# Second-half activation copies moved to VectorE, a ready semaphore per token half, and a reordered, piece-by-piece down projection

A Trainium2 kernel in raw Bass, reviewed for correctness before it was run.

## The reference

~~~python
import numpy as np
import jax
import jax.numpy as jnp
def _softmax(x, axis=-1):
    return jax.nn.softmax(x, axis=axis)
def _gelu(x):
    return jax.nn.gelu(x, approximate=True)
def _silu(x):
    return jax.nn.silu(x)
def _sigmoid(x):
    return jax.nn.sigmoid(x)
def _layernorm(x, axis=-1, eps=1e-05):
    m = jnp.mean(x, axis=axis, keepdims=True)
    v = jnp.var(x, axis=axis, keepdims=True)
    return (x - m) / jnp.sqrt(v + eps)
def _scatter_add(tgt, idx, src, axis=0):
    return tgt.at[idx].add(src)
def _segment_sum(src, seg, n):
    return jax.ops.segment_sum(src, seg, n)
kernel_name = 'mk_flamingo_gated_d1_seqx_r4_b92c81'
def setup_inputs(seed: int=0):
    np.random.seed(seed)
    _w = jnp.asarray
    def _rec_inputs():
        import jax
        import jax.numpy as jnp
        _rk = jax.random.key(seed)
        x = -0.0002928 + 1 * jax.random.normal(jax.random.fold_in(_rk, 1), (2, 1024, 256), jnp.float32)
        _lenS = 1024 - jax.random.randint(jax.random.fold_in(_rk, 7), (2,), 0, max(1, 1024 // 4) + 1, jnp.int32)
        _lenS2 = 77 - jax.random.randint(jax.random.fold_in(_rk, 8), (2,), 0, max(1, 77 // 4) + 1, jnp.int32)
        _ctx_1024P = jax.random.normal(jax.random.fold_in(_rk, 11), (2, 16, 256), jnp.float32)
        _ctx_1024c = jax.random.dirichlet(jax.random.fold_in(_rk, 511), 0.3 * jnp.ones((16,), jnp.float32), (2, 77))
        _ctx_1024t = jnp.einsum('bsk,bkd->bsd', _ctx_1024c, _ctx_1024P)
        _ctx_1024t = _ctx_1024t * jax.lax.rsqrt(jnp.mean(jnp.square(_ctx_1024t)) + 1e-12) * 0.953939
        ctx_1024 = 4.13588e-05 + 0.999923 * (_ctx_1024t + 0.3 * jax.random.normal(jax.random.fold_in(_rk, 611), (2, 77, 256), jnp.float32))
        _g = jax.random.normal(jax.random.fold_in(_rk, 9001), (2, 1), jnp.float32)
        _g = jnp.sign(_g) * jnp.maximum(jnp.abs(_g), 1.0) + (_g == 0) * 1.0
        g_xattn = _g[0]
        g_ffn = _g[1]
        return (x, ctx_1024, g_xattn, g_ffn)
    x, ctx_1024, g_xattn, g_ffn = _rec_inputs()
    def _L0_xattn_setup():
        import jax, jax.numpy as jnp
        import numpy as np
        DIM = 256
        NUM_HEADS = 16
        DIM_HEAD = 64
        INNER = NUM_HEADS * DIM_HEAD
        SCALE = DIM_HEAD ** (-0.5)
        def _layernorm(x, gamma, beta, eps=1e-05):
            mu = jnp.mean(x, axis=-1, keepdims=True)
            var = jnp.mean(jnp.square(x - mu), axis=-1, keepdims=True)
            return (x - mu) * jax.lax.rsqrt(var + eps) * gamma + beta
        key = jax.random.key(seed)
        ks = jax.random.split(key, 8)
        B, SQ, SK = (2, 512, 1024)
        x = jax.random.normal(ks[0], (B, SQ, DIM), dtype=jnp.float32)
        context = jax.random.normal(ks[1], (B, SK, DIM), dtype=jnp.float32)
        ln_gamma = jnp.ones((DIM,), jnp.float32)
        ln_beta = jnp.zeros((DIM,), jnp.float32)
        w_q = jax.random.normal(ks[2], (DIM, INNER), dtype=jnp.float32) / np.sqrt(DIM)
        w_kv = jax.random.normal(ks[3], (DIM, 2 * INNER), dtype=jnp.float32) / np.sqrt(DIM)
        w_out = jax.random.normal(ks[4], (INNER, DIM), dtype=jnp.float32) / np.sqrt(INNER)
        b_out = jnp.zeros((DIM,), jnp.float32)
        gate = jnp.array([0.5], jnp.float32)
        return {'x': x, 'context': context, 'ln_gamma': ln_gamma, 'ln_beta': ln_beta, 'w_q': w_q, 'w_kv': w_kv, 'w_out': w_out, 'b_out': b_out, 'gate': gate}
    _L0_xattn_all = _L0_xattn_setup()
    _L0_xattn_in = {k: v for k, v in _L0_xattn_all.items() if k in ('ln_gamma', 'ln_beta', 'w_q', 'w_kv', 'w_out', 'b_out', 'gate')}
    del _L0_xattn_all
    def _L0_ffn_setup():
        import jax, jax.numpy as jnp
        import numpy as np
        QMAX = 127.0
        def _ste_round(v):
            return v + jax.lax.stop_gradient(jnp.round(v) - v)
        def _act_fake_quant(x, clip_factor):
            scale = jax.nn.sigmoid(clip_factor) * jnp.max(jnp.abs(x)) / QMAX
            return jnp.clip(_ste_round(x / scale), -QMAX - 1.0, QMAX) * scale
        def _weight_fake_quant(w):
            scale = jnp.max(jnp.abs(w), axis=1, keepdims=True) / QMAX
            return jnp.clip(_ste_round(w / scale), -QMAX - 1.0, QMAX) * scale
        key = jax.random.key(seed)
        k1, k2, k3, k4 = jax.random.split(key, 4)
        B, S, H, I = (8, 2048, 256, 704)
        return {'x': jax.random.normal(k1, (B, S, H), dtype=jnp.float32), 'clip_x': jnp.full((1,), 4.0, dtype=jnp.float32), 'clip_down': jnp.full((1,), 4.0, dtype=jnp.float32), 'w_gate': jax.random.normal(k2, (I, H), dtype=jnp.float32) * 0.02, 'w_up': jax.random.normal(k3, (I, H), dtype=jnp.float32) * 0.02, 'w_down': jax.random.normal(k4, (H, I), dtype=jnp.float32) * 0.02}
    _L0_ffn_all = _L0_ffn_setup()
    _L0_ffn_in = {k: v for k, v in _L0_ffn_all.items() if k in ('clip_x', 'clip_down', 'w_gate', 'w_up', 'w_down')}
    del _L0_ffn_all
    return {'x': x, 'ctx_1024': ctx_1024, 'g_xattn': g_xattn, 'g_ffn': g_ffn, 'L0_xattn_ln_gamma': _L0_xattn_in['ln_gamma'], 'L0_xattn_ln_beta': _L0_xattn_in['ln_beta'], 'L0_xattn_w_q': _L0_xattn_in['w_q'], 'L0_xattn_w_kv': _L0_xattn_in['w_kv'], 'L0_xattn_w_out': _L0_xattn_in['w_out'], 'L0_xattn_b_out': _L0_xattn_in['b_out'], 'L0_xattn_gate': _L0_xattn_in['gate'], 'L0_ffn_clip_x': _L0_ffn_in['clip_x'], 'L0_ffn_clip_down': _L0_ffn_in['clip_down'], 'L0_ffn_w_gate': _L0_ffn_in['w_gate'], 'L0_ffn_w_up': _L0_ffn_in['w_up'], 'L0_ffn_w_down': _L0_ffn_in['w_down']}
def reference(x, ctx_1024, g_xattn, g_ffn, L0_xattn_ln_gamma, L0_xattn_ln_beta, L0_xattn_w_q, L0_xattn_w_kv, L0_xattn_w_out, L0_xattn_b_out, L0_xattn_gate, L0_ffn_clip_x, L0_ffn_clip_down, L0_ffn_w_gate, L0_ffn_w_up, L0_ffn_w_down):
    import jax
    import jax.numpy as jnp
    def _L0_xattn_ref(x, context, ln_gamma, ln_beta, w_q, w_kv, w_out, b_out, gate):
        import jax, jax.numpy as jnp
        import numpy as np
        DIM = 256
        NUM_HEADS = 16
        DIM_HEAD = 64
        INNER = NUM_HEADS * DIM_HEAD
        SCALE = DIM_HEAD ** (-0.5)
        def _layernorm(x, gamma, beta, eps=1e-05):
            mu = jnp.mean(x, axis=-1, keepdims=True)
            var = jnp.mean(jnp.square(x - mu), axis=-1, keepdims=True)
            return (x - mu) * jax.lax.rsqrt(var + eps) * gamma + beta
        B, SQ, _ = x.shape
        SK = context.shape[1]
        xn = _layernorm(x, ln_gamma, ln_beta)
        q = (xn @ w_q).reshape(B, SQ, NUM_HEADS, DIM_HEAD)
        kv = context @ w_kv
        k, v = jnp.split(kv, 2, axis=-1)
        k = k.reshape(B, SK, NUM_HEADS, DIM_HEAD)
        v = v.reshape(B, SK, NUM_HEADS, DIM_HEAD)
        scores = jnp.einsum('bqhd,bkhd->bhqk', q * SCALE, k)
        attn = jax.nn.softmax(scores, axis=-1)
        out = jnp.einsum('bhqk,bkhd->bqhd', attn, v).reshape(B, SQ, INNER)
        out = out @ w_out + b_out
        return out * jnp.tanh(gate[0])
    def _L0_ffn_ref(x, clip_x, clip_down, w_gate, w_up, w_down):
        import jax, jax.numpy as jnp
        import numpy as np
        QMAX = 127.0
        def _ste_round(v):
            return v + jax.lax.stop_gradient(jnp.round(v) - v)
        def _act_fake_quant(x, clip_factor):
            scale = jax.nn.sigmoid(clip_factor) * jnp.max(jnp.abs(x)) / QMAX
            return jnp.clip(_ste_round(x / scale), -QMAX - 1.0, QMAX) * scale
        def _weight_fake_quant(w):
            scale = jnp.max(jnp.abs(w), axis=1, keepdims=True) / QMAX
            return jnp.clip(_ste_round(w / scale), -QMAX - 1.0, QMAX) * scale
        xq = _act_fake_quant(x, clip_x[0])
        gate = jnp.einsum('bsh,ih->bsi', xq, _weight_fake_quant(w_gate))
        up = jnp.einsum('bsh,ih->bsi', xq, _weight_fake_quant(w_up))
        h = _act_fake_quant(jax.nn.silu(gate) * up, clip_down[0])
        return jnp.einsum('bsi,hi->bsh', h, _weight_fake_quant(w_down))
    x = x + jnp.tanh(g_xattn[0]) * _L0_xattn_ref(_layernorm(x, axis=-1), ctx_1024, L0_xattn_ln_gamma, L0_xattn_ln_beta, L0_xattn_w_q, L0_xattn_w_kv, L0_xattn_w_out, L0_xattn_b_out, L0_xattn_gate)
    x = x + jnp.tanh(g_ffn[0]) * _L0_ffn_ref(_layernorm(x, axis=-1), L0_ffn_clip_x, L0_ffn_clip_down, L0_ffn_w_gate, L0_ffn_w_up, L0_ffn_w_down)
    return x
_drawn_inputs = setup_inputs
def setup_inputs(seed=0):
    import zlib
    import numpy as np
    out = dict(_drawn_inputs(seed))
    spreads = {'L0_xattn_ln_gamma': (1.0, 0.6),
     'L0_xattn_ln_beta': (0.0, 0.8),
     'L0_xattn_b_out': (0.0, 0.1)}
    factors = {}
    for name, (base, spread) in spreads.items():
        noise = np.random.default_rng([zlib.crc32(name.encode()), seed]).standard_normal(out[name].shape)
        drawn = base * np.exp(spread * noise) if base else spread * noise
        out[name] = jnp.asarray(drawn.astype(out[name].dtype))
    for name, factor in factors.items():
        out[name] = (out[name] * factor).astype(out[name].dtype)
    return out
~~~

## The kernel before

This version passed the check below.

Parts that the change does not touch are left out, as marked.

~~~python
import concourse.bass as bass
from concourse import mybir
from contextlib import ExitStack
import numpy as np
def flamingo_gated_cross_attention_then_quantised_ffn(
    nc: bass.Bass,
    x_in: bass.AP,
    ctx_in: bass.AP,
    g_xattn: bass.AP,
    g_ffn: bass.AP,
    ln_gamma: bass.AP,
    ln_beta: bass.AP,
    w_q: bass.AP,
    w_kv: bass.AP,
    w_out: bass.AP,
    b_out: bass.AP,
    gate: bass.AP,
    clip_x: bass.AP,
    clip_down: bass.AP,
    w_gate: bass.AP,
    w_up: bass.AP,
    w_down: bass.AP,
    y_out: bass.AP,
):
    fp32, fp16, bf16 = mybir.dt.float32, mybir.dt.float16, mybir.dt.bfloat16
    ALU = mybir.AluOpType
    ACT = mybir.ActivationFunctionType
    AX = mybir.AxisListType
    P = 128
    B, S, D = x_in.shape
    KEYS = ctx_in.shape[1]
    INNER = w_q.shape[1]
    DH = 64
    H = INNER // DH
    PAIRS = H // 2
    SCALE = float(DH) ** -0.5
    FF = w_gate.shape[0]
    KD = D // P
    TILES = B * S // P
    BT = S // P
    HK = H * KEYS
    EPS = 1e-5
    QMAX = 127.0
    MAGIC = 1.5 * 2.0 ** 23
    HB = [6, 5, 5]
    H0 = [0, 6, 11]
    NB3 = 3
    JB = -(-HK // P)
    JLAST = HK - (JB - 1) * P + 1
    PTB = [4, 4, JB - 8]
    FB = FF // P
    FR = FF - FB * P
    assert FR * 2 == P and JLAST <= P
    ctx = ExitStack()
    with ctx:
        def sb(name, shape, dt):
            return ctx.enter_context(nc.sbuf_tensor(name, shape, dt))
        def sem(name):
            return ctx.enter_context(nc.semaphore(name))
        banks = [ctx.enter_context(nc.psum_tensor(f"bank{i}", [P, 512], fp32)) for i in range(8)]
# ... lines 61 to 66 left out
        M = M_room[:, :].rearrange("p (a i b h k) -> p a i b h k", a=2, i=KD, b=B, h=H)
        VW = sb("VW", [P, B, JB, 2, D], fp16)
        Ssb = sb("Ssb", [P, 2, JB * P], fp32)
        PT = sb("PT", [P, 2, 2, JB, P], fp16)
# ... lines 71 to 105 left out
        UNITS = 2 * (2 * FB + 1)
# ... lines 107 to 109 left out
        PREP = 3 * KD * INNER + 2 * PAIRS * D + 2 * PAIRS * B * KEYS + KD * B * KEYS + 4 * 512
# ... lines 111 to 125 left out
        VWT = area[:, 0:KD * B * (HK + 1)].rearrange("p (i b n) -> p i b n", i=KD, b=B)
# ... lines 127 to 132 left out
        hq = [a.bitcast(bf16).rearrange("p (a f t) -> p a f t", a=2, f=FB)
              for a in (area[:, words:words + 2 * FB * 256],
                        Ssb[:, :, :].rearrange("p a n -> p (a n)")[:, 0:2 * FB * 256])]
        hq_rest = area[:, words + 2 * FB * 256:words + 2 * FB * 256 + 512].bitcast(bf16)\
            .rearrange("p (a t) -> p a t", a=2)
        vw_room = VW[:, :, :, :, :].rearrange("p b j a n -> p (b j a n)")
        silu = vw_room[:, 0:3 * 1024].bitcast(fp32).rearrange("p (a t) -> p a t", a=3)
        up_sb = vw_room[:, 3 * 1024:5 * 1024].bitcast(fp32).rearrange("p (a t) -> p a t", a=2)
        xq = vw_room[:, 5 * 1024:5 * 1024 + 2 * 4 * D].bitcast(bf16).rearrange("p (a q n) -> p a q n", a=2, q=4)
        xqT = xnT[:, 1, :, :].bitcast(bf16)
        y_sb = M_room[:, :].bitcast(fp32)[:, 0:TILES * D].rearrange("p (a t n) -> p a t n", a=4, t=4)
        OT = FB + 1
# ... lines 145 to 197 left out
        s_we = sem("w_block_placed")
        s_wfix = sem("w_rest_placed")
        s_drow = sem("dscale_row_in_psum")
        s_drow_sb = sem("dscale_row_ready")
        s_ve2 = sem("ln2_var_eps")
        s_root2 = sem("ln2_root")
        s_rstd2 = sem("ln2_rstd")
        s_xm = sem("x_scale_step")
        s_colx = sem("xmax_column")
        s_rowx = sem("xmax_row_in_psum")
        s_onex = sem("xmax_one")
        s_allx = sem("xmax_all")
        s_xmul = sem("x_multipliers_ready")
        s_gus = sem("gate_up_scales_ready")
        s_xr = [sem(f"x_rounded{g}") for g in range(4)]
        s_xcl = sem("x_clipped")
        s_xq = [sem(f"x_integers{g}") for g in range(4)]
        s_xqp = sem("xqT_in_psum")
        s_xqT = sem("xqT_ready")
        s_g = sem("gate_in_psum")
        s_u = sem("up_in_psum")
        s_silu = sem("silu_ready")
        s_up = sem("up_copied")
        s_h = sem("h_by_dve")
        s_hp = sem("h_by_pool")
        s_hm = sem("h_max_ready")
        s_colh = sem("hmax_column")
        s_rowh = sem("hmax_row_in_psum")
        s_oneh = sem("hmax_one")
        s_allh = sem("hmax_all")
        s_hs = sem("h_scale_step")
        s_hinv = sem("h_scale_ready")
        s_orow = sem("out_row_ready")
        s_hr = [sem(f"h_rounded{n}") for n in range(14)]
        s_hc = sem("h_clipped")
        s_hq = sem("h_integers")
        s_hcp = sem("h_clipped_by_pool")
        s_hqp = sem("h_integers_by_pool")
        s_dn = sem("down_ready")
        s_ot = sem("out_scaled")
        s_y = sem("y_ready")
        s_ylast = sem("y_last_ready")
        s_store = [sem(f"y_stored{a}") for a in range(4)]
        KJ = [(0, 3), (3, 6), (6, 8)]
        MJ = [slice(a + e, min(a + 6, H), 2) for a in range(0, H, 6) for e in range(2)]
        J_CTX = 0
        J_K = 1
        J_COL = J_K + len(KJ)
        J_WQ = J_COL + 1
        J_M = J_WQ + 4
        J_X0 = J_M + KD * len(MJ)
        J_V = J_X0 + KD
        J_X1 = J_V + len(KJ)
        J_VT = J_X1 + KD
        J_X2 = J_VT + KD * len(MJ)
        J_X3 = J_X2 + KD
        J_VW = J_X3 + KD
        JOBS = J_VW + B * JB // 2
        J_X = [J_X0, J_X1, J_X2, J_X3]
        bank_of = [n % 8 for n in range(J_X0)] + [3 + n % 5 for n in range(J_X2 - J_X0)]\
            + [3 + (3 + n) % 5 for n in range(JOBS - J_X2)]
        def bank(n):
            return banks[bank_of[n]]
        def reads(n):
            return bank_of[:n + 1].count(bank_of[n])
        PER_HEAD = [(q + e, i) for q in range(0, len(MJ), 2) for i in range(KD) for e in range(2)]
        small_in = [g_xattn, gate, g_ffn, clip_x, clip_down]
        def permuted(n, hs):
            return bank(n)[:, 0:len(range(H)[hs]) * B * KEYS].rearrange("p (h b k) -> p b h k", b=B, k=KEYS)
        PIECES = [[(0, 1), (1, 3), (3, 5)]] * 4
        def unit(n):
            half, q = divmod(n, 2 * FB + 1)
            return half, min(q // 2, FB), q % 2
        GROUPS = [(n, n + 1) for n in range(0, 2 * FB, 2)] + [(2 * FB,)]
        GROUPS += [tuple(n + 2 * FB + 1 for n in g) for g in GROUPS]
        def by_pool(n):
            return n % 2 == 1 and n < UNITS - 1
        def h_dst(n):
            half, f, a = unit(n)
            if f == FB:
                return h_rest[:, 512 * half:512 * half + 512]
            return h_sb[:, f, 1024 * half + 512 * a:1024 * half + 512 * a + 512]
        def pieces():
            out = []
            for cnk in range(4):
                for a, z in PIECES[cnk]:
                    out.append((h_sb[:, a:z, 512 * cnk:512 * cnk + 512], hq[cnk // 2][:, cnk % 2, a:z, :]))
                if cnk % 2 == 0:
                    half = cnk // 2
                    out.append((h_rest[:, 512 * half:512 * half + 512], hq_rest[:, half, :]))
            return out
        POOL_PIECES = [10, 11]
        DVE_PIECES = [n for n in range(14) if n not in POOL_PIECES]
        HQ_BY = [len([n for n in DVE_PIECES if n < z]) for z in (4, 7, 11, 14)]
        HQP_BY = [len([n for n in POOL_PIECES if n < z]) for z in (4, 7, 11, 14)]
        SECOND = 6
        block = ctx.enter_context(nc.Block())
        @block.sync
        def _(sp):
            x_v = x_in.rearrange("b (t p) d -> p (b t) d", p=P)
            kv_v = w_kv.rearrange("(i p) n -> p i n", p=P)
            def load_x(g):
                sp.dma_start(x_sb[:, 4 * g:4 * g + 4, :], x_v[:, 4 * g:4 * g + 4, :]).then_inc(s_x[g], 16)
            sp.dma_start(ctx_sb, ctx_in.rearrange("b k d -> k b d")).then_inc(s_ctx, 16)
            for q, (a, z) in enumerate(((0, KJ[0][1]), (KJ[0][1], PAIRS))):
                sp.dma_start(wk_sb[:, :, P * a:P * z], kv_v[:, :, P * a:P * z]).then_inc(s_wk[q], 16)
            sp.dma_start(wq_sb, w_q.rearrange("(i p) n -> p i n", p=P)).then_inc(s_wq, 16)
            load_x(0)
            for n, a in enumerate((ln_gamma, ln_beta, b_out)):
                sp.dma_start(rows[KD * n:KD * n + KD, :], a.rearrange("(i p) -> i p", p=P)).then_inc(s_rows, 16)
            sp.dma_start(wv_sb, kv_v[:, :, INNER:2 * INNER]).then_inc(s_wv, 16)
            load_x(1)
            sp.dma_start(wo_sb, w_out.rearrange("(r p) n -> p r n", p=P)).then_inc(s_wo, 16)
            for n, a in enumerate(small_in):
# ... lines 312 to 315 left out
            for n, w in enumerate((w_gate, w_up)):
                sp.dma_start(wf[:, 0:FB, n, :], w[0:FB * P, :].rearrange("(f p) n -> p f n", p=P)).then_inc(s_wf, 16)
                for half in range(2):
                    sp.dma_start(wf[FR * half:FR * half + FR, FB, n, :], w[FB * P:FF, :]).then_inc(s_wf, 16)
            d_v = w_down.rearrange("(i p) n -> p i n", p=P)
            sp.dma_start(wdf[:, :, 0:FF], d_v).then_inc(s_wd, 16)
            sp.dma_start(wdf[:, :, FF:FF + FR], d_v[:, :, FB * P:FF]).then_inc(s_wd, 16)
            y_v = y_out.rearrange("b (t p) d -> p (b t) d", p=P)
            for g in range(3):
# ... lines 325 to 329 left out
            for g in range(4):
                sp.wait_ge(s_store[g], 32 if g == 3 else 16)
        @block.gpsimd
        def _(pool):
# ... lines 334 to 350 left out
            def view(a, par, c):
                return a[:, par, H0[c] * KEYS:(H0[c] + HB[c]) * KEYS].rearrange("p (h k) -> p h k", k=KEYS)
            def wide(a, par, c):
                return a[:, par, H0[c]:H0[c] + HB[c]].unsqueeze(2).to_broadcast([P, HB[c], KEYS])
            def normalise(i, par, parts=range(NB3)):
                pool.wait_ge(s_rsum, i + 1)
# ... lines 357 to 378 left out
            gu = wT[:, :, 0:2 * KD, :]
            pool.tensor_copy(gu[:, FB + 1, :, FR:P], gu[:, FB, :, FR:P]).then_inc(s_wfix, 1)
            pool.memset(gu[:, FB + 1, :, 0:FR], 0.0).then_inc(s_wfix, 1)
            pool.wait_ge(s_wfix, 1)
            pool.memset(gu[:, FB, :, FR:P], 0.0).then_inc(s_wfix, 1)
            pool.wait_ge(s_xmul, 1)
            for g in (2, 3):
# ... lines 386 to 392 left out
            for k, n in enumerate(POOL_PIECES):
# ... lines 394 to 397 left out
                pool.wait_ge(s_hcp, k + 1)
                pool.tensor_scalar(dst, dst, -QMAX - 1.0, None, ALU.max).then_inc(s_hqp, 1)
            for n in range(TILES // 2 - 2):
                pool.wait_ge(s_ot, n + 1)
                pool.tensor_tensor(y_sb[:, n // 2, 2 * (n % 2):2 * (n % 2) + 2, :], otmp[:, n % OT, :, :],
                                   x_sb[:, 2 * n:2 * n + 2, :], ALU.add).then_inc(s_y, 1)
        @block.scalar
        def _(act):
            act.preload_act_table(ACT.Sqrt)
            def read(n, out, in_, func=ACT.Copy, **kw):
                act.wait_ge(s_job, n + 1)
                return act.activation(out, in_, func, **kw)
# ... lines 410 to 425 left out
            def part(par, c):
                return Ssb[:, par, H0[c] * KEYS:(H0[c] + HB[c]) * KEYS]
            def hi(t, par, first=False):
                for c in range(NB3):
                    act.wait_ge(s_pt, 3 * t + c + 1)
                    if c == 0 and not first:
                        act.wait_ge(s_pv, t - 1)
                    act.activation(PT[:, par, 0, 4 * c:4 * c + PTB[c], :].rearrange("p j t -> p (j t)"),
                                   banks[3 + c][:, 0:PTB[c] * P], ACT.Copy).then_inc(s_hi, 1)
            def copies(i, par, first=False):
                for c in range(NB3):
                    act.wait_ge(s_scores, 3 * i + c + 1)
                    if c == 0 and not first:
                        act.wait_ge(s_pt, 3 * (i - 1))
                    act.activation(part(par, c), banks[c][:, 0:HB[c] * KEYS], ACT.Copy).then_inc(s_copied, 1)
            def exps(i, par, also=None):
                for c in range(NB3):
# ... lines 443 to 449 left out
            def folded(qs):
                for q in qs:
# ... lines 452 to 456 left out
                    else:
                        read(n, VW[:, b, j, 0, :], src[:, 0, :])
                        act.activation(VW[0:JLAST, b, j + 1, 0, :], src[0:JLAST, 1, :], ACT.Copy).then_inc(s_vwhi, 1)
            done(J_CTX, read(J_CTX, ctxT.rearrange("p i n -> p (i n)"), bank(J_CTX)[:, 0:KD * B * KEYS]))
            projected(J_K, kT, SCALE, range(3))
# ... lines 462 to 475 left out
            projected(J_V, vT, 1.0, [2])
            copies(0, 0, True)
            roots(2)
            affine(1)
            roots(3)
            act.wait_ge(s_small, 16 * len(small_in))
            act.activation(sc[:, 0:3], small[:, 0:3], ACT.Tanh).then_inc(s_gate, 1)
            act.activation(sc[:, 3:5], small[:, 3:5], ACT.Exp, scale=-1.0).then_inc(s_gate, 1)
            exps(0, 0)
            for b in range(B):
                act.activation(VWT[:, :, b, HK], cols[:, 2 * KD:3 * KD], ACT.Copy).then_inc(s_bcol, 1)
            for k, (q, i) in enumerate(PER_HEAD):
                if k == 6:
                    copies(1, 1, True)
                n = J_VT + k
                dst = VWT[:, i, :, 0:HK].rearrange("p b (h k) -> p b h k", k=KEYS)[:, :, MJ[q], :]
                done(n, read(n, dst, permuted(n, MJ[q])))
            hi(0, 0, True)
            affine(2)
            exps(1, 1)
# ... lines 496 to 500 left out
            folded(range(7, B * JB // 2))
            hi(1, 1, True)
            copies(3, 1)
            exps(3, 1)
            act.wait_ge(s_wready, 1)
            with act.Fori(2, TILES // 2) as pair:
# ... lines 507 to 522 left out
                copies(i + 1, 1)
                exps(i + 1, 1, also=f)
                act.activation(wT[:, bass.ds(f, 1), :, :].rearrange("p f i n -> p (f i n)"),
                               banks[7][:, :].bitcast(bf16)[:, 0:3 * D], ACT.Copy).then_inc(s_we, 1)
            hi(TILES - 2, 0)
            act.preload_act_table(ACT.Sqrt)
            hi(TILES - 1, 1)
            act.wait_ge(s_drow, 1)
            act.activation(dscale_row[:, :], banks[7][:, 0:D], ACT.Copy).then_inc(s_drow_sb, 1)
            for n, (a, z) in enumerate(((0, TILES - 1), (TILES - 1, TILES))):
                act.wait_ge(s_ve2, n + 1)
                act.activation(root[:, 1, a:z], var_e[:, 1, a:z], ACT.Sqrt).then_inc(s_root2, 1)
            act.preload_act_table(ACT.Silu)
            act.wait_ge(s_xmul, 1)
            for t in range(4, 8):
                ins = act.activation(xc[:, t, :], xc[:, t, :], ACT.Identity, scale=xmul[:, t:t + 1],
                                     bias=magic[:, 0:1])
            ins.then_inc(s_xr[1], 1)
            def spread(g):
                act.wait_ge(s_xqp, g + 1)
                act.activation(xqT[:, :, 512 * g:512 * g + 512],
                               banks[6 + g % 2][:, :].bitcast(bf16).rearrange("p (i t) -> p i t", i=KD),
                               ACT.Copy).then_inc(s_xqT, 1)
            spread(0)
            spread(1)
            act.wait_ge(s_gus, 1)
            for n in range(UNITS):
                if n == SECOND:
                    spread(2)
                    spread(3)
                _, f, _ = unit(n)
                act.wait_ge(s_g, n + 1)
                if n >= 3:
                    if n % 2:
                        act.wait_ge(s_h, (n - 3) // 2 + 1)
                    else:
                        act.wait_ge(s_hp, (n - 3) // 2 + 1)
                act.activation(silu[:, n % 3, :], banks[n % 3][:, :], ACT.Silu, scale=gus[:, f, 0:1])\
                    .then_inc(s_silu, 1)
                if by_pool(n):
                    act.wait_ge(s_u, n + 1)
                    if n >= 4:
                        act.wait_ge(s_hp, n // 2 - 1)
                    act.activation(up_sb[:, n // 2 % 2, :], banks[3 + n % 3][:, :], ACT.Copy,
                                   scale=gus[:, f, 1:2]).then_inc(s_up, 1)
            act.wait_ge(s_hinv, 1)
            for n, (src, _) in enumerate(pieces()):
                if n not in POOL_PIECES:
                    act.activation(src, src, ACT.Identity, scale=sc[:, 20:21], bias=magic[:, 0:1])\
                        .then_inc(s_hr[n], 1)
        @block.vector
        def _(dve):
# ... lines 575 to 614 left out
            def lo(t, par, c):
                dve.wait_ge(s_hi, 3 * t + c + 1)
                flat = PT[:, par, :, 4 * c:4 * c + PTB[c], :].rearrange("p a j t -> p a (j t)")
                dve.tensor_tensor(flat[:, 1, :], banks[3 + c][:, 0:PTB[c] * P], flat[:, 0, :], ALU.subtract)\
                    .then_inc(s_lo, 1)
            def heads(par, c):
                return Ssb[:, par, H0[c] * KEYS:(H0[c] + HB[c]) * KEYS].rearrange("p (h k) -> p h k", k=KEYS)
            def maxima(i, par, c):
                dve.wait_ge(s_copied, 3 * i + c + 1)
# ... lines 624 to 631 left out
            def largest(t):
                xcs = xc[:, bass.ds(t, 1), :].rearrange("p a n -> p (a n)")
                dve.tensor_reduce(amax[:, bass.ds(t, 1)], xcs, AX.X, ALU.max, apply_absolute_value=True)\
                    .then_inc(s_am, 1)
            def variance(a, z, var):
                dve.tensor_scalar(var_e[:, 1, a:z], var, EPS, None, ALU.add).then_inc(s_ve2, 1)
            def step(i, par, soft=True, low=True, res=True, big=True, bk=6, last=False):
                t, tp = i - 3, 1 - par
                if big:
# ... lines 641 to 733 left out
            dve.wait_ge(s_wd, 16 * 2)
            link(dve.tensor_reduce(dmax[:, :], wdf[:, :, :], AX.X, ALU.max, apply_absolute_value=True), s_wmax)
            link(dve.tensor_scalar(dscale[:, :], dmax[:, :], 1.0 / QMAX, None, ALU.mult), s_wmax)
            dve.reciprocal(dinv[:, :], dscale[:, :]).then_inc(s_wready, 1)
            dve.wait_ge(s_tgate, 3)
            step(3, 1, big=False, bk=7)
            with dve.Fori(2, TILES // 2) as pair:
                i = dve.snap(pair * 2)
# ... lines 742 to 745 left out
            dve.tensor_tensor(heads(1, 2), heads(1, 2), rs_last, ALU.mult).then_inc(s_norm, 1)
            step(TILES, 0, soft=False)
            step(TILES + 1, 1, soft=False)
            dve.wait_ge(s_mvc, TILES - 1)
            variance(0, TILES - 1, mv2[:, 0:TILES - 1, 1])
# ... lines 751 to 753 left out
            largest(TILES - 2)
            step(TILES + 2, 0, soft=False, low=False, big=False, bk=0, last=True)
            dve.wait_ge(s_xc, TILES)
            largest(TILES - 1)
# ... lines 758 to 763 left out
            dve.wait_ge(s_rowx, 1)
            dve.tensor_reduce(row1[:, 0:1], banks[2][0:1, 0:P], AX.X, ALU.max).then_inc(s_onex, 1)
            dve.wait_ge(s_allx, 1)
            link(dve.tensor_scalar(sc[:, 11:12], banks[1][:, 0:1], sc[:, 8:9], 1.0 / QMAX, ALU.mult, ALU.mult), s_xm)
            link(dve.reciprocal(sc[:, 12:13], sc[:, 11:12]), s_xm)
            dve.tensor_scalar(xmul[:, :], rstd[:, 1, :], sc[:, 12:13], None, ALU.mult).then_inc(s_xmul, 1)
# ... lines 770 to 773 left out
            def integers(g):
                dve.wait_ge(s_xr[g], 1)
                if g >= 2:
                    dve.wait_ge(s_xqp, g - 1)
                dve.tensor_scalar(xq[:, g % 2, :, :], xc[:, 4 * g:4 * g + 4, :], MAGIC + QMAX, MAGIC, ALU.min,
                                  ALU.subtract).then_inc(s_xcl, 1)
# ... lines 780 to 787 left out
            def h_max(k):
                g = GROUPS[k]
                for n in g:
                    if by_pool(n):
                        dve.wait_ge(s_hp, n // 2 + 1)
                    else:
                        dve.wait_ge(s_h, (n + 1) // 2 + 1)
                half, f, _ = unit(g[0])
                src = h_sb[:, f, 1024 * half:1024 * half + 1024] if f < FB else h_dst(g[0])
                dve.tensor_reduce(hm[:, k:k + 1], src, AX.X, ALU.max, apply_absolute_value=True).then_inc(s_hm, 1)
            def multiply(n):
                _, f, _ = unit(n)
                dve.wait_ge(s_silu, n + 1)
                dve.wait_ge(s_u, n + 1)
                dve.scalar_tensor_tensor(out=h_dst(n), in0=banks[3 + n % 3][:, :], scalar=gus[:, f, 1:2],
                                         in1=silu[:, n % 3, :], op0=ALU.mult, op1=ALU.mult).then_inc(s_h, 1)
            for n in range(0, UNITS, 2):
                multiply(n)
                for k, g in enumerate(GROUPS):
                    if g[-1] in (n - 3, n - 2):
                        h_max(k)
            multiply(UNITS - 1)
            h_max(len(GROUPS) - 2)
            h_max(len(GROUPS) - 1)
            dve.wait_ge(s_hm, len(GROUPS))
            dve.tensor_reduce(sc[:, 13:14], hm[:, 0:len(GROUPS)], AX.X, ALU.max).then_inc(s_colh, 1)
            dve.wait_ge(s_rowh, 1)
            dve.tensor_reduce(row1[:, 1:2], banks[6][0:1, 0:P], AX.X, ALU.max).then_inc(s_oneh, 1)
            dve.wait_ge(s_allh, 1)
            link(dve.tensor_scalar(sc[:, 14:15], banks[7][:, 0:1], sc[:, 9:10], 1.0 / QMAX, ALU.mult, ALU.mult), s_hs)
            dve.reciprocal(sc[:, 20:21], sc[:, 14:15]).then_inc(s_hinv, 1)
            dve.wait_ge(s_drow_sb, 1)
            dve.tensor_scalar(out_row[:, :], dscale_row[:, :], sc[:, 14:15], sc[:, 2:3], ALU.mult, ALU.mult)\
                .then_inc(s_orow, 1)
            dve.wait_ge(s_orow, 1)
            def scaled(n):
                dve.wait_ge(s_dn, n + 1)
                if n >= OT:
                    dve.wait_ge(s_y, n - OT + 1)
                dve.tensor_tensor(otmp[:, n % OT, :, :],
                                  banks[n % 6][:, :].rearrange("p (t n) -> p t n", t=2),
                                  out_row[:, :].unsqueeze(1).to_broadcast([P, 2, D]), ALU.mult).then_inc(s_ot, 1)
            def clipped(k):
                if k < len(DVE_PIECES):
                    n = DVE_PIECES[k]
                    src, dst = pieces()[n]
                    dve.wait_ge(s_hr[n], 1)
                    dve.tensor_scalar(dst, src, MAGIC + QMAX, MAGIC, ALU.min, ALU.subtract).then_inc(s_hc, 1)
                if k > 0:
                    _, dst = pieces()[DVE_PIECES[k - 1]]
                    dve.wait_ge(s_hc, k)
                    dve.tensor_scalar(dst, dst, -QMAX - 1.0, None, ALU.max).then_inc(s_hq, 1)
            for k in range(len(DVE_PIECES) + 1):
                if k == HQ_BY[2] + 1:
                    scaled(0)
                    scaled(1)
                clipped(k)
            for n in range(2, 8):
                scaled(n)
            for n in (6, 7):
                dve.wait_ge(s_ot, n + 1)
                dve.tensor_tensor(y_sb[:, 3, 2 * n - 12:2 * n - 10, :], otmp[:, n % OT, :, :],
                                  x_sb[:, 2 * n:2 * n + 2, :], ALU.add).then_inc(s_ylast, 1)
        @block.tensor
        def _(pe):
            def claim(n):
                if reads(n) > 1:
                    pe.wait_ge(s_read[bank_of[n]], reads(n) - 1)
                if n >= J_X2 and bank_of[n] < 6 and bank_of[n] not in bank_of[J_X2:n]:
                    pe.wait_ge(s_lo, bank_of[n] - 2)
            def was_read(n):
                pe.wait_ge(s_read[bank_of[n]], reads(n))
# ... lines 860 to 867 left out
            def project(j0, w):
                for q, (a, z) in enumerate(KJ):
                    n = j0 + q
                    if w is wk_sb and q < 2:
                        pe.wait_ge(s_wk[q], 16)
                    claim(n)
# ... lines 874 to 877 left out
                    ins.then_inc(s_job, 1)
            def per_head(j0, left, right, made):
                for q in range(0, len(MJ), 2):
                    for n in made[q // 2]:
                        was_read(n)
                    for i in range(KD):
                        n = j0 + KD * q + 2 * i
                        claim(n)
                        claim(n + 1)
                        for k in range(len(range(H)[MJ[q]])):
                            for e in range(2):
                                h = range(H)[MJ[q + e]][k]
                                o = DH * e
                                ins = pe.matmul(bank(n + e)[:, k * B * KEYS:(k + 1) * B * KEYS],
                                                left[o:o + DH, h // 2, P * i:P * i + P], right[o:o + DH, h // 2, :],
                                                start=True, stop=True)
                        ins.then_inc(s_job, 2)
            def transposed_x(g):
                pe.wait_ge(s_xn[g], 1)
                for i in range(KD):
# ... lines 898 to 902 left out
                    ins.then_inc(s_job, 1)
            def scores(i, bt, first=False):
                for c in range(NB3):
                    if not first:
                        pe.wait_ge(s_copied, 3 * (i - 1) + c + 1)
                    k = 0
                    for kd in range(KD):
                        for a, m in ((0, 0), (1, 0), (0, 1)):
                            rhs = M[:, m, kd, bass.ds(bt, 1), H0[c]:H0[c] + HB[c], :].rearrange("p b h k -> p (b h k)")
                            ins = pe.matmul(banks[c][:, 0:HB[c] * KEYS], xnT[:, a, kd, bass.ds(i * P, P)], rhs,
                                            start=k == 0, stop=k == 3 * KD - 1)
                            k += 1
                    ins.then_inc(s_scores, 1)
            def transposes(t, par, first=False):
                pe.wait_ge(s_norm, 3 * t + 3)
                for c in range(NB3):
# ... lines 919 to 924 left out
                    ins.then_inc(s_pt, 1)
            def attend(t, bt, par, first=False, bk=6):
                pe.wait_ge(s_lo, 3 * t + 3)
                if not first:
# ... lines 929 to 957 left out
            pe.wait_ge(s_xlo, KD)
            scores(0, 0, True)
            transposed_x(1)
            scores(1, 0)
# ... lines 962 to 965 left out
            pe.wait_ge(s_const, 5)
            transposes(0, 0, True)
            transposed_x(2)
            transposed_x(3)
# ... lines 970 to 972 left out
            for q in range(B * JB // 2):
# ... lines 974 to 979 left out
                for k in range(2):
                    b, j = divmod(2 * q + k, JB)
                    w = P if j < JB - 1 else JLAST
                    for i in range(KD):
                        ins = pe.transpose(bank(n)[0:w, D * k + P * i:D * k + P * i + P],
# ... lines 985 to 988 left out
            transposes(1, 1)
            attend(0, 0, 0, True, bk=7)
            attend(1, 0, 1, True)
            pe.wait_ge(s_xlo, 4 * KD)
            with pe.Fori(2, TILES // 2) as pair:
# ... lines 994 to 1002 left out
                pe.wait_ge(s_wi, f + 1)
                dst = banks[7][:, :].bitcast(bf16)
                for n in range(3 * KD):
                    ins = pe.transpose(dst[:, P * n:P * n + P], w_int[:, n, :], ident16[:, :])
                ins.then_inc(s_wt, 1)
                attend(i - 1, ba, 1)
            transposes(TILES - 2, 0)
            pe.wait_ge(s_we, FB + 1)
            for i in range(KD):
                ins = pe.matmul(banks[7][:, P * i:P * i + P], dscale[:, i:i + 1].to_broadcast([P, P]), ident[:, :],
                                start=True, stop=True)
            ins.then_inc(s_drow, 1)
            transposes(TILES - 1, 1)
            attend(TILES - 2, B - 1, 0)
            attend(TILES - 1, B - 1, 1, True, bk=0)
            pe.wait_ge(s_colx, 1)
            pe.transpose(banks[2][0:1, 0:P], sc[:, 10:11], ident[:, :]).then_inc(s_rowx, 1)
            pe.wait_ge(s_onex, 1)
            pe.matmul(banks[1][:, 0:1], ones_row[:, :], row1[:, 0:1], start=True, stop=True).then_inc(s_allx, 1)
            pe.wait_ge(s_drow_sb, 1)
            def transposed_integers(g):
                pe.wait_ge(s_xq[g], 1)
                if g >= 2:
                    pe.wait_ge(s_xqT, g - 1)
                dst = banks[6 + g % 2][:, :].bitcast(bf16).rearrange("p (i t) -> p i t", i=KD)
                for q in range(4):
                    for i in range(KD):
                        ins = pe.transpose(dst[:, i, P * q:P * q + P], xq[:, g % 2, q, P * i:P * i + P],
                                           ident16[:, :])
                ins.then_inc(s_xqp, 1)
            transposed_integers(0)
            transposed_integers(1)
            pe.wait_ge(s_wfix, 3)
            pe.wait_ge(s_gus, 1)
            for n in range(UNITS):
                if n == SECOND - 1:
                    transposed_integers(2)
                    transposed_integers(3)
                half, f, a = unit(n)
                pe.wait_ge(s_xqT, 2 * half + (2 if f == FB else 1 + a))
                terms = [(f, 2 * half + a)] if f < FB else [(FB, 2 * half), (FB + 1, 2 * half + 1)]
                for w, bk, s in ((0, n % 3, s_g), (KD, 3 + n % 3, s_u)):
                    if n >= 3:
                        if w == 0:
                            pe.wait_ge(s_silu, n - 2)
                        elif (n - 3) % 2:
                            pe.wait_ge(s_up, (n - 3) // 2 + 1)
                        else:
                            pe.wait_ge(s_h, (n - 3) // 2 + 1)
                    k = 0
                    for blk, cnk in terms:
                        for i in range(KD):
                            ins = pe.matmul(banks[bk][:, :], wT[:, blk, w + i, :], xqT[:, i, 512 * cnk:512 * cnk + 512],
                                            start=k == 0, stop=k == KD * len(terms) - 1)
                            k += 1
                    ins.then_inc(s, 1)
            pe.wait_ge(s_colh, 1)
            pe.transpose(banks[6][0:1, 0:P], sc[:, 13:14], ident[:, :]).then_inc(s_rowh, 1)
            pe.wait_ge(s_oneh, 1)
            pe.matmul(banks[7][:, 0:1], ones_row[:, :], row1[:, 1:2], start=True, stop=True).then_inc(s_allh, 1)
            for cnk in range(4):
                half, a = cnk // 2, cnk % 2
                pe.wait_ge(s_hq, HQ_BY[cnk])
                if HQP_BY[cnk]:
                    pe.wait_ge(s_hqp, HQP_BY[cnk])
                for q in range(2):
                    n = 2 * cnk + q
                    if n >= 6:
                        pe.wait_ge(s_ot, n - 5)
                    for u in range(2):
                        tok = 256 * q + 128 * u
                        out = banks[n % 6][:, D * u:D * u + D]
                        for f in range(FB):
                            pe.matmul(out, hq[half][:, a, f, tok:tok + P],
                                      wT[:, f, 2 * KD:3 * KD, :].rearrange("p i n -> p (i n)"), start=f == 0, stop=False)
                        o = FR * a
                        ins = pe.matmul(out, hq_rest[o:o + FR, half, tok:tok + P],
                                        wT[o:o + FR, FB, 2 * KD:3 * KD, :].rearrange("p i n -> p (i n)"),
                                        start=False, stop=True)
                    ins.then_inc(s_dn, 1)
_INS = ['x', 'ctx_1024', 'g_xattn', 'g_ffn', 'L0_xattn_ln_gamma', 'L0_xattn_ln_beta', 'L0_xattn_w_q',
        'L0_xattn_w_kv', 'L0_xattn_w_out', 'L0_xattn_b_out', 'L0_xattn_gate', 'L0_ffn_clip_x',
        'L0_ffn_clip_down', 'L0_ffn_w_gate', 'L0_ffn_w_up', 'L0_ffn_w_down']
_OUTS = [((2, 1024, 256), 'float32')]
def kernel(**inputs):
    import numpy as _np
    import concourse.bacc as _bacc
    from concourse import mybir as _mybir
    from concourse.bass_utils import run_bass_kernel_spmd as _run
    nc = _bacc.Bacc("TRN2", target_bir_lowering=False, num_devices=1)
    arrays, args = {}, []
    for name in _INS:
        a = _np.ascontiguousarray(inputs[name])
        arrays[f"in_{name}_dram"] = a
        args.append(nc.dram_tensor(f"in_{name}_dram", a.shape, _mybir.dt.from_np(a.dtype), kind="ExternalInput").ap())
    for i, (shape, dtype) in enumerate(_OUTS):
        dt = _mybir.dt.from_np(_np.dtype(dtype))
        args.append(nc.dram_tensor(f"out_{i}_dram", shape, dt, kind="ExternalOutput").ap())
    flamingo_gated_cross_attention_then_quantised_ffn(nc, *args)
    r = _run(nc, [arrays], core_ids=[0])
    got = tuple(r.results[0][f"out_{i}_dram"] for i in range(len(_OUTS)))
    return got[0]
~~~

## The change

The change takes the last two copies of the transposed quantised activations off ScalarE, which also runs the SiLU stream, and lets VectorE make them right after its first multiply. TensorE therefore transposes those groups before units 1 and 2, and each half of `xqT` gets its own semaphore because a different engine now fills it. The down projection waits for each quantised piece of `h` just before the first matmul that uses it, running two PSUM banks side by side with the feature block outside. VectorE also scales the first two output tiles one clipping step earlier.

~~~diff
--- before.py
+++ after.py
@@ -212,9 +212,9 @@
         s_xr = [sem(f"x_rounded{g}") for g in range(4)]
         s_xcl = sem("x_clipped")
         s_xq = [sem(f"x_integers{g}") for g in range(4)]
         s_xqp = sem("xqT_in_psum")
-        s_xqT = sem("xqT_ready")
+        s_xqT = [sem(f"xqT_half{h}_ready") for h in range(2)]
         s_g = sem("gate_in_psum")
         s_u = sem("up_in_psum")
         s_silu = sem("silu_ready")
         s_up = sem("up_copied")
@@ -288,10 +288,11 @@
             return out
         POOL_PIECES = [10, 11]
         DVE_PIECES = [n for n in range(14) if n not in POOL_PIECES]
         HQ_BY = [len([n for n in DVE_PIECES if n < z]) for z in (4, 7, 11, 14)]
-        HQP_BY = [len([n for n in POOL_PIECES if n < z]) for z in (4, 7, 11, 14)]
-        SECOND = 6
+        def spread(copy, g, *how):
+            return copy(xqT[:, :, 512 * g:512 * g + 512],
+                        banks[6 + g % 2][:, :].bitcast(bf16).rearrange("p (i t) -> p i t", i=KD), *how)
         block = ctx.enter_context(nc.Block())
         @block.sync
         def _(sp):
             x_v = x_in.rearrange("b (t p) d -> p (b t) d", p=P)
@@ -537,20 +538,13 @@
             for t in range(4, 8):
                 ins = act.activation(xc[:, t, :], xc[:, t, :], ACT.Identity, scale=xmul[:, t:t + 1],
                                      bias=magic[:, 0:1])
             ins.then_inc(s_xr[1], 1)
-            def spread(g):
+            for g in range(2):
                 act.wait_ge(s_xqp, g + 1)
-                act.activation(xqT[:, :, 512 * g:512 * g + 512],
-                               banks[6 + g % 2][:, :].bitcast(bf16).rearrange("p (i t) -> p i t", i=KD),
-                               ACT.Copy).then_inc(s_xqT, 1)
-            spread(0)
-            spread(1)
+                spread(act.activation, g, ACT.Copy).then_inc(s_xqT[0], 1)
             act.wait_ge(s_gus, 1)
             for n in range(UNITS):
-                if n == SECOND:
-                    spread(2)
-                    spread(3)
                 _, f, _ = unit(n)
                 act.wait_ge(s_g, n + 1)
                 if n >= 3:
                     if n % 2:
@@ -802,8 +796,12 @@
                 dve.scalar_tensor_tensor(out=h_dst(n), in0=banks[3 + n % 3][:, :], scalar=gus[:, f, 1:2],
                                          in1=silu[:, n % 3, :], op0=ALU.mult, op1=ALU.mult).then_inc(s_h, 1)
             for n in range(0, UNITS, 2):
                 multiply(n)
+                if n == 0:
+                    for g in (2, 3):
+                        dve.wait_ge(s_xqp, g + 1)
+                        spread(dve.tensor_copy, g).then_inc(s_xqT[1], 1)
                 for k, g in enumerate(GROUPS):
                     if g[-1] in (n - 3, n - 2):
                         h_max(k)
             multiply(UNITS - 1)
@@ -837,9 +835,9 @@
                     _, dst = pieces()[DVE_PIECES[k - 1]]
                     dve.wait_ge(s_hc, k)
                     dve.tensor_scalar(dst, dst, -QMAX - 1.0, None, ALU.max).then_inc(s_hq, 1)
             for k in range(len(DVE_PIECES) + 1):
-                if k == HQ_BY[2] + 1:
+                if k == HQ_BY[2]:
                     scaled(0)
                     scaled(1)
                 clipped(k)
             for n in range(2, 8):
@@ -1022,9 +1020,9 @@
             pe.wait_ge(s_drow_sb, 1)
             def transposed_integers(g):
                 pe.wait_ge(s_xq[g], 1)
                 if g >= 2:
-                    pe.wait_ge(s_xqT, g - 1)
+                    pe.wait_ge(s_xqT[0], g - 1)
                 dst = banks[6 + g % 2][:, :].bitcast(bf16).rearrange("p (i t) -> p i t", i=KD)
                 for q in range(4):
                     for i in range(KD):
                         ins = pe.transpose(dst[:, i, P * q:P * q + P], xq[:, g % 2, q, P * i:P * i + P],
@@ -1034,13 +1032,12 @@
             transposed_integers(1)
             pe.wait_ge(s_wfix, 3)
             pe.wait_ge(s_gus, 1)
             for n in range(UNITS):
-                if n == SECOND - 1:
-                    transposed_integers(2)
-                    transposed_integers(3)
+                if n in (1, 2):
+                    transposed_integers(n + 1)
                 half, f, a = unit(n)
-                pe.wait_ge(s_xqT, 2 * half + (2 if f == FB else 1 + a))
+                pe.wait_ge(s_xqT[half], 2 if f == FB else 1 + a)
                 terms = [(f, 2 * half + a)] if f < FB else [(FB, 2 * half), (FB + 1, 2 * half + 1)]
                 for w, bk, s in ((0, n % 3, s_g), (KD, 3 + n % 3, s_u)):
                     if n >= 3:
                         if w == 0:
@@ -1059,28 +1056,38 @@
             pe.wait_ge(s_colh, 1)
             pe.transpose(banks[6][0:1, 0:P], sc[:, 13:14], ident[:, :]).then_inc(s_rowh, 1)
             pe.wait_ge(s_oneh, 1)
             pe.matmul(banks[7][:, 0:1], ones_row[:, :], row1[:, 1:2], start=True, stop=True).then_inc(s_allh, 1)
+            def made(n):
+                if n in DVE_PIECES:
+                    pe.wait_ge(s_hq, DVE_PIECES.index(n) + 1)
+                else:
+                    pe.wait_ge(s_hqp, POOL_PIECES.index(n) + 1)
+            n = 0
             for cnk in range(4):
                 half, a = cnk // 2, cnk % 2
-                pe.wait_ge(s_hq, HQ_BY[cnk])
-                if HQP_BY[cnk]:
-                    pe.wait_ge(s_hqp, HQP_BY[cnk])
                 for q in range(2):
-                    n = 2 * cnk + q
-                    if n >= 6:
-                        pe.wait_ge(s_ot, n - 5)
-                    for u in range(2):
-                        tok = 256 * q + 128 * u
-                        out = banks[n % 6][:, D * u:D * u + D]
-                        for f in range(FB):
-                            pe.matmul(out, hq[half][:, a, f, tok:tok + P],
-                                      wT[:, f, 2 * KD:3 * KD, :].rearrange("p i n -> p (i n)"), start=f == 0, stop=False)
-                        o = FR * a
-                        ins = pe.matmul(out, hq_rest[o:o + FR, half, tok:tok + P],
-                                        wT[o:o + FR, FB, 2 * KD:3 * KD, :].rearrange("p i n -> p (i n)"),
-                                        start=False, stop=True)
-                    ins.then_inc(s_dn, 1)
+                    if 2 * cnk + q >= 6:
+                        pe.wait_ge(s_ot, 2 * cnk + q - 5)
+                for u in range(2):
+                    for f in range(FB + 1):
+                        if u == 0 and f in [p[0] for p in PIECES[cnk]] + [FB] * (a == 0):
+                            made(n)
+                            n += 1
+                        for q in range(2):
+                            tok = 256 * q + 128 * u
+                            out = banks[(2 * cnk + q) % 6][:, D * u:D * u + D]
+                            if f < FB:
+                                pe.matmul(out, hq[half][:, a, f, tok:tok + P],
+                                          wT[:, f, 2 * KD:3 * KD, :].rearrange("p i n -> p (i n)"),
+                                          start=f == 0, stop=False)
+                            else:
+                                o = FR * a
+                                ins = pe.matmul(out, hq_rest[o:o + FR, half, tok:tok + P],
+                                                wT[o:o + FR, FB, 2 * KD:3 * KD, :].rearrange("p i n -> p (i n)"),
+                                                start=False, stop=True)
+                                if u == 1:
+                                    ins.then_inc(s_dn, 1)
 _INS = ['x', 'ctx_1024', 'g_xattn', 'g_ffn', 'L0_xattn_ln_gamma', 'L0_xattn_ln_beta', 'L0_xattn_w_q',
         'L0_xattn_w_kv', 'L0_xattn_w_out', 'L0_xattn_b_out', 'L0_xattn_gate', 'L0_ffn_clip_x',
         'L0_ffn_clip_down', 'L0_ffn_w_gate', 'L0_ffn_w_up', 'L0_ffn_w_down']
 _OUTS = [((2, 1024, 256), 'float32')]
~~~

## The check

The check is the build for the chip, then a run in the instruction-level simulator with its race detector on. The run must end, and the outputs must be finite and agree with the reference within bounds. The ways it can end:

A. it passes
B. a data race: two accesses to the same memory (SBUF, PSUM or DRAM) that nothing orders, a PSUM bank conflict among them
C. a semaphore race: a wait that different increments can meet, or an increment or clear that is not ordered with a wait and can change what the wait sees
D. deadlock or hang: instructions wait on each other for ever, whether the build finds the cycle, the simulator stops, or the run times out
E. NaN or inf turns up in an output or on the way
F. wrong values: finite, but they differ from the reference by more than the check allows
G. a read of memory that was never written or still holds another tile's data, or an access out of bounds
H. the build refuses the kernel: no space, an operand or instruction that the hardware rules do not allow, or a check of the builder such as low-precision accumulation
I. the chip stops the program with an error

## The review, before the run

**Start order of the second-half transposes (least trusted).** TensorE calls `transposed_integers(n + 1)` at n = 1 and 2.
- They wait on `s_xq[2]` and `s_xq[3]`. The visible multiply loop has no `integers` call, so VectorE must run all four before `multiply(0)`, in lines left out.
- `integers(2)` and `integers(3)` need `s_xqp` at 1 and 2. TensorE reaches both before the unit loop.
- After `multiply(0)` VectorE waits for `s_xqp` 3, then 4. The fourth increment comes before unit 2. From `transposed_integers(0)` until then TensorE needs only `s_xq`, `s_wfix` (GpSimd), `s_xqT[0]` (ScalarE) and `s_gus`. Unit 1 waits for `s_xqT[0]` at 2, and its `n >= 3` guards are off.
- The first wait on a later multiply is `s_h` 2 (unit 5), after both copies. There is no cycle.

**Banks 6 and 7.**
- Group 2 overwrites bank 6 after `pe.wait_ge(s_xqT[0], g - 1)` gives 1. Group 3 overwrites bank 7 after 2. ScalarE makes exactly those two increments, in order.
- VectorE then reads each bank after its `s_xqp` wait.
- The later h-max transpose and broadcast into banks 6 and 7 follow TensorE's own wait for `s_xqT[1]` at 2, so both reads are finished.

**`xqT` as reused `xnT` space.** VectorE writes columns 1024 to 2047 only after `s_xqp` reaches 3. TensorE makes that increment after every scores matmul that read the old contents. Half 0 uses disjoint columns.

**Semaphore counts.** `s_xqT[0]` has two ScalarE increments and `s_xqT[1]` two VectorE ones. Waits are 1 + a, or 2 for the remainder unit, which reads both chunks of its half. Splitting the semaphore avoids one count with two unordered writers.

**Down projection pieces.**
- `FB` is 5. For a = 0 the waits fall at f = 0, 1, 3, 5; for a = 1 at 0, 1, 3. That is 4 + 3 + 4 + 3 = 14, the order of `pieces()`.
- Pieces 0 to 9 map to `s_hq` 1 to 10, pieces 10 and 11 to `s_hqp` 1 and 2, pieces 12 and 13 to `s_hq` 11 and 12.
- Each block is awaited at or before its first use. The remainder awaited at a = 0 also covers a = 1.
- Both q loops and the u = 1 pass reuse pieces already awaited. VectorE's later writes go to disjoint slices of `hq`.

**Accumulation groups.** The q loop interleaves two groups in two different banks. The Trainium skill's PSUM page says a starting matmul clears written bits over its whole bank on the quadrants it writes. Here u = 0 reaches `stop=True` in both banks before u = 1 starts in either, so no open partial sum loses its bits. The f order per output is unchanged, so the sums are too.

**Completion and bank reuse.** `s_dn` is incremented on the last u = 1 matmul of each q, two per chunk and eight in all, in bank order. The last chunk reuses banks 0 and 1 after `s_ot` reaches 1 and 2. The first down matmuls follow the h-max chain, which follows every read of banks 0 to 5.

**Earlier `scaled(0)` and `scaled(1)`.** `HQ_BY` is [4, 7, 10, 12]. At k = 10 VectorE has published nine pieces. These calls need chunk 0 only, hence four. TensorE can then block on piece 9, which VectorE publishes immediately afterwards in `clipped(10)`. `otmp`'s allocation is left out, but its six-slot indexing matches `wf`, which is dead by then.

**Operands, names and numerics.**
- `dve.tensor_copy` reads the same bf16 PSUM view ScalarE read and writes SBUF bf16. The values are integers of magnitude at most 128, exact in bf16.
- The shared `spread` passes `ACT.Copy` only for ScalarE.
- `SECOND` and `HQP_BY` have no remaining visible use. There is one more semaphore than before.

Remaining doubt: a left-out line that uses an old name, or an alias of `otmp`.

A 0.92, B 0.02, C 0.01, D 0.02, E 0.003, F 0.01, G 0.004, H 0.01, I 0.003.
Forecast: A

## The result

The version passed the check.

## Why

The run passed. No earlier failing try and no run with a part left out is shown, so the reasons below come from reading the code. The slips are not run.

**Order of the second-half transposes.** In VectorE's code the two copies stand after `multiply(0)` and before `multiply(2)`; each waits with `dve.wait_ge(s_xqp, g + 1)`, that is for 3 and then 4. TensorE makes those increments before units 1 and 2, through `if n in (1, 2): transposed_integers(n + 1)`. Up to there TensorE needs nothing from a later multiply. Its first wait on `multiply(2)` is for `s_h` at 2, in unit 5.

One slip would have been to place the transposes late, group 2 before unit 5 and group 3 before unit 6. Unit 5 would then wait for `s_h` at 2 before TensorE reached the fourth transpose, while VectorE waited for `s_xqp` 4 in front of `multiply(2)`. Neither could go on.

**Banks 6 and 7.** ScalarE reads both for groups 0 and 1 and increments `s_xqT[0]` after each. TensorE overwrites them only after `pe.wait_ge(s_xqT[0], g - 1)`, which is 1 for group 2 and 2 for group 3. VectorE is then the only reader, behind `s_xqp`. The h-max transpose follows the units of half 1, where TensorE waits for `s_xqT[1]` at 2. A slip to `s_xqT[1]` in the guard of group 2 would have made TensorE wait for a VectorE copy that itself needs group 2.

**`xqT` counts.** `pe.wait_ge(s_xqT[half], 2 if f == FB else 1 + a)` asks for at most 2, and each semaphore gets exactly two increments from one engine. Keeping the old `2 * half` offset would have asked the second semaphore for 3 or 4, which never comes.

**Accumulation.** The loop order is `u`, `f`, `q`. The two open groups are in `banks[(2 * cnk + q) % 6]`, hence in two different banks. The two values of `u` share a bank, but u = 0 ends with `stop=True` before u = 1 starts.

Had `u` gone inside `f`, the start of u = 1 would have cleared the written bits of the whole bank, as the Trainium skill's page on PSUM states. On a chip the next matmul of u = 0 would have replaced its partial sum, giving finite wrong values.

**Piece counts.** `made(n)` runs only at u = 0, at f = 0, 1, 3, 5 for a = 0 and f = 0, 1, 3 for a = 1. That is 4 + 3 + 4 + 3 = 14, the order of `pieces()`. Dropping `* (a == 0)` would have run n past 13, and `POOL_PIECES.index(14)` would have failed while the kernel was being built.

**Completion.** `s_dn` is incremented at `if u == 1`, once per q, so eight times in bank order. `scaled(0)` and `scaled(1)` now come at k = 10, after nine pieces are published; chunk 0 needs four. Chunk 3 reuses banks 0 and 1 after `s_ot` 1 and 2.

**Not settled.** Lines left out hold the calls of `integers` and the place of `otmp`. The pass is consistent with both, but the text above does not show them. Whether the change makes the kernel faster is not shown either.

## On a chip

The simulator pass does not show timing on a chip, so whether the copies on VectorE and the finer waits save anything is open. The Trainium skill's page on PSUM says the hardware neither arbitrates bank collisions nor guards the written bits; by the code, semaphores order the accesses to banks 6 and 7 and each open sum has its own bank. No chip run is shown.

## The review in hindsight

The forecast was right. Two steps decided it. One was tracing the wait for `s_xqp` 3 and 4 against TensorE's first need of a later multiply, "`s_h` 2 (unit 5)", which closed the deadlock question. The other was the remark that "u = 0 reaches `stop=True` in both banks before u = 1 starts in either", which closed the question of lost partial sums.

One statement was not worked out: "Splitting the semaphore avoids one count with two unordered writers." By the code the two writers are ordered. VectorE's copies come after `multiply(0)`, which waits with `dve.wait_ge(s_silu, n + 1)`, and ScalarE increments `s_silu` only after its own two copies. The split makes each count simple to read, but the lack of order named there is not in the code; a single shared semaphore was not run. This did not affect the forecast.

The review's remaining doubt, an old name or the place of `otmp` in lines left out, was fair, since the printed text could not close it.

## What to carry to other kernels

When work moves to another engine, place its new wait in that engine's code order and find the first instruction on the producer that needs, directly or through another engine, something behind that wait; the producer must publish before it gets there. When matmul loops are reordered, list which accumulation groups are open at once and check that no starting matmul falls in a PSUM bank and quadrant where another group is open, because it clears the written bits of the whole bank there. When one coarse wait becomes several fine ones, count every call over all trips against the list of pieces, including the pieces that another engine makes.
